# Rebalancing duplicate-edge comparison between the scalar and vector engines in `build_counts`, and the release condition for reloading key rows

A Trainium2 kernel in raw Bass, reviewed for correctness before it was run.

## The reference

~~~python
import numpy as np
import jax
import jax.numpy as jnp
def _softmax(x, axis=-1):
    return jax.nn.softmax(x, axis=axis)
def _gelu(x):
    return jax.nn.gelu(x, approximate=True)
def _silu(x):
    return jax.nn.silu(x)
def _sigmoid(x):
    return jax.nn.sigmoid(x)
def _layernorm(x, axis=-1, eps=1e-05):
    m = jnp.mean(x, axis=axis, keepdims=True)
    v = jnp.var(x, axis=axis, keepdims=True)
    return (x - m) / jnp.sqrt(v + eps)
def _scatter_add(tgt, idx, src, axis=0):
    return tgt.at[idx].add(src)
def _segment_sum(src, seg, n):
    return jax.ops.segment_sum(src, seg, n)
kernel_name = 'mk_gnn_resnorm_d4_gnn_r32_03b42f'
def setup_inputs(seed: int=0):
    np.random.seed(seed)
    _w = jnp.asarray
    def _rec_inputs():
        import jax
        import jax.numpy as jnp
        _gk = jax.random.key(seed)
        x = -0.0003713 + 1 * jax.random.normal(jax.random.fold_in(_gk, 1), (3125, 128), jnp.float32)
        _s = jax.random.randint(jax.random.fold_in(_gk, 2), (50000,), 0, 3125, jnp.int32)
        _d = jax.random.randint(jax.random.fold_in(_gk, 3), (50000,), 0, 3125, jnp.int32)
        _loop = jnp.arange(3125, dtype=jnp.int32)
        src = jnp.concatenate([_s, _d, _loop])
        dst = jnp.concatenate([_d, _s, _loop])
        _o = jnp.argsort(dst, stable=True)
        src = src[_o]
        dst = dst[_o]
        return (x, src, dst)
    x, src, dst = _rec_inputs()
    def _L0_gnn_setup():
        import jax, jax.numpy as jnp
        import numpy as np
        N_NODES = 3125
        key = jax.random.key(seed)
        k1, k2, k3, k4, k5 = jax.random.split(key, 5)
        in_dim, out_dim = (128, 128)
        x = jax.random.normal(k1, (N_NODES, in_dim), dtype=jnp.float32)
        edge_index = jax.random.randint(k2, (2, 18750), 0, N_NODES, dtype=jnp.int64)
        s = 1.0 / np.sqrt(in_dim)
        W_rel = jax.random.uniform(k3, (out_dim, in_dim), jnp.float32, -s, s)
        W_root = jax.random.uniform(k4, (out_dim, in_dim), jnp.float32, -s, s)
        b_rel = jax.random.uniform(k5, (out_dim,), jnp.float32, -s, s)
        return {'x': x, 'edge_index': edge_index, 'W_rel': W_rel, 'W_root': W_root, 'b_rel': b_rel}
    _L0_gnn_all = _L0_gnn_setup()
    _L0_gnn_in = {k: v for k, v in _L0_gnn_all.items() if k in ('W_rel', 'W_root', 'b_rel')}
    del _L0_gnn_all
    def _L1_gnn_setup():
        import jax, jax.numpy as jnp
        import numpy as np
        N_NODES = 3125
        N_EDGES = 50000
        D_IN = 128
        D_OUT = 128
        key = jax.random.key(seed)
        k1, k2, k3 = jax.random.split(key, 3)
        x = jax.random.normal(k1, (N_NODES, D_IN), dtype=jnp.float32)
        edge_index = jax.random.randint(k2, (2, N_EDGES), 0, N_NODES, dtype=jnp.int32)
        W = jax.random.normal(k3, (D_IN, D_OUT), dtype=jnp.float32) / np.sqrt(D_IN)
        b = jnp.zeros((D_OUT,), dtype=jnp.float32)
        return {'x': x, 'edge_index': edge_index, 'W': W, 'b': b}
    _L1_gnn_all = _L1_gnn_setup()
    _L1_gnn_in = {k: v for k, v in _L1_gnn_all.items() if k in ('W', 'b')}
    del _L1_gnn_all
    def _L2_gnn_setup():
        import jax, jax.numpy as jnp
        import numpy as np
        N_NODES = 50000
        D = 128
        N_EDGES = 25000
        def _gcn_layer(h, W, b, row, col, mask, n_nodes):
            h = h @ W.T + b
            deg = jax.ops.segment_sum(mask.astype(h.dtype), row, num_segments=n_nodes)
            deg_inv_sqrt = jnp.where(deg > 0, jax.lax.rsqrt(jnp.maximum(deg, 1.0)), 0.0)
            norm = deg_inv_sqrt[row] * deg_inv_sqrt[col] * mask.astype(h.dtype)
            msg = norm[:, None] * h[row]
            return jax.ops.segment_sum(msg, col, num_segments=n_nodes)
        key = jax.random.key(seed)
        ks = jax.random.split(key, 9)
        x = jax.random.normal(ks[0], (N_NODES, D), dtype=jnp.float32)
        edge_index = jax.random.randint(ks[1], (2, N_EDGES), 0, N_NODES, dtype=jnp.int64)
        lim = 1.0 / np.sqrt(D)
        params = {}
        for i in range(3):
            params[f'W{i}'] = jax.random.uniform(ks[2 + 2 * i], (D, D), jnp.float32, -lim, lim)
            params[f'b{i}'] = jax.random.uniform(ks[3 + 2 * i], (D,), jnp.float32, -lim, lim)
        return {'x': x, 'edge_index': edge_index, **params}
    _L2_gnn_all = _L2_gnn_setup()
    _L2_gnn_in = {k: v for k, v in _L2_gnn_all.items() if k in ('W0', 'b0', 'W1', 'b1', 'W2', 'b2')}
    del _L2_gnn_all
    def _L3_gnn_setup():
        import jax, jax.numpy as jnp
        import numpy as np
        import math
        N_NODES = 50000
        N_EDGES = 20000
        IN_FEATS = 128
        HEADS = 8
        OUT_FEATS = 16
        D_FF = 4 * IN_FEATS
        def layer_norm(x, g, b, eps=1e-05):
            mu = jnp.mean(x, axis=-1, keepdims=True)
            var = jnp.mean(jnp.square(x - mu), axis=-1, keepdims=True)
            return (x - mu) * jax.lax.rsqrt(var + eps) * g + b
        key = jax.random.key(seed)
        ks = jax.random.split(key, 10)
        s = 0.05
        return {'feat': jax.random.normal(ks[0], (N_NODES, IN_FEATS), jnp.float32), 'src': jax.random.randint(ks[1], (N_EDGES,), 0, N_NODES, jnp.int32), 'dst': jax.random.randint(ks[2], (N_EDGES,), 0, N_NODES, jnp.int32), 'Wq': jax.random.normal(ks[3], (IN_FEATS, HEADS * OUT_FEATS), jnp.float32) * s, 'Wk': jax.random.normal(ks[4], (IN_FEATS, HEADS * OUT_FEATS), jnp.float32) * s, 'Wv': jax.random.normal(ks[5], (IN_FEATS, HEADS * OUT_FEATS), jnp.float32) * s, 'ln1_g': jnp.ones((IN_FEATS,), jnp.float32), 'ln1_b': jnp.zeros((IN_FEATS,), jnp.float32), 'W1': jax.random.normal(ks[6], (IN_FEATS, D_FF), jnp.float32) * s, 'b1': jnp.zeros((D_FF,), jnp.float32), 'prelu_a': jnp.full((D_FF,), 0.25, jnp.float32), 'W2': jax.random.normal(ks[7], (D_FF, IN_FEATS), jnp.float32) * s, 'b2': jnp.zeros((IN_FEATS,), jnp.float32)}
    _L3_gnn_all = _L3_gnn_setup()
    _L3_gnn_in = {k: v for k, v in _L3_gnn_all.items() if k in ('Wq', 'Wk', 'Wv', 'ln1_g', 'ln1_b', 'W1', 'b1', 'prelu_a', 'W2', 'b2')}
    del _L3_gnn_all
    return {'x': x, 'src': src, 'dst': dst, 'L0_gnn_W_rel': _L0_gnn_in['W_rel'], 'L0_gnn_W_root': _L0_gnn_in['W_root'], 'L0_gnn_b_rel': _L0_gnn_in['b_rel'], 'L1_gnn_W': _L1_gnn_in['W'], 'L1_gnn_b': _L1_gnn_in['b'], 'L2_gnn_W0': _L2_gnn_in['W0'], 'L2_gnn_b0': _L2_gnn_in['b0'], 'L2_gnn_W1': _L2_gnn_in['W1'], 'L2_gnn_b1': _L2_gnn_in['b1'], 'L2_gnn_W2': _L2_gnn_in['W2'], 'L2_gnn_b2': _L2_gnn_in['b2'], 'L3_gnn_Wq': _L3_gnn_in['Wq'], 'L3_gnn_Wk': _L3_gnn_in['Wk'], 'L3_gnn_Wv': _L3_gnn_in['Wv'], 'L3_gnn_ln1_g': _L3_gnn_in['ln1_g'], 'L3_gnn_ln1_b': _L3_gnn_in['ln1_b'], 'L3_gnn_W1': _L3_gnn_in['W1'], 'L3_gnn_b1': _L3_gnn_in['b1'], 'L3_gnn_prelu_a': _L3_gnn_in['prelu_a'], 'L3_gnn_W2': _L3_gnn_in['W2'], 'L3_gnn_b2': _L3_gnn_in['b2']}
def reference(x, src, dst, L0_gnn_W_rel, L0_gnn_W_root, L0_gnn_b_rel, L1_gnn_W, L1_gnn_b, L2_gnn_W0, L2_gnn_b0, L2_gnn_W1, L2_gnn_b1, L2_gnn_W2, L2_gnn_b2, L3_gnn_Wq, L3_gnn_Wk, L3_gnn_Wv, L3_gnn_ln1_g, L3_gnn_ln1_b, L3_gnn_W1, L3_gnn_b1, L3_gnn_prelu_a, L3_gnn_W2, L3_gnn_b2):
    import jax
    import jax.numpy as jnp
    def _L0_gnn_ref(x, edge_index, W_rel, W_root, b_rel):
        import jax, jax.numpy as jnp
        import numpy as np
        N_NODES = 3125
        src, dst = (edge_index[0], edge_index[1])
        agg = jax.ops.segment_sum(x[src], dst, num_segments=N_NODES)
        out = agg @ W_rel.T + b_rel + x @ W_root.T
        return out
    def _L1_gnn_ref(x, edge_index, W, b):
        import jax, jax.numpy as jnp
        import numpy as np
        N_NODES = 3125
        N_EDGES = 50000
        D_IN = 128
        D_OUT = 128
        N = x.shape[0]
        src, dst = (edge_index[0], edge_index[1])
        loop = jnp.arange(N, dtype=src.dtype)
        src = jnp.concatenate([src, loop])
        dst = jnp.concatenate([dst, loop])
        deg = jax.ops.segment_sum(jnp.ones(dst.shape, dtype=x.dtype), dst, num_segments=N)
        deg_inv_sqrt = jax.lax.rsqrt(deg)
        norm = deg_inv_sqrt[src] * deg_inv_sqrt[dst]
        h = x @ W
        msg = h[src] * norm[:, None]
        out = jax.ops.segment_sum(msg, dst, num_segments=N)
        return jax.nn.relu(out + b)
    def _L2_gnn_ref(x, edge_index, W0, b0, W1, b1, W2, b2):
        import jax, jax.numpy as jnp
        import numpy as np
        N_NODES = 50000
        D = 128
        N_EDGES = 25000
        def _gcn_layer(h, W, b, row, col, mask, n_nodes):
            h = h @ W.T + b
            deg = jax.ops.segment_sum(mask.astype(h.dtype), row, num_segments=n_nodes)
            deg_inv_sqrt = jnp.where(deg > 0, jax.lax.rsqrt(jnp.maximum(deg, 1.0)), 0.0)
            norm = deg_inv_sqrt[row] * deg_inv_sqrt[col] * mask.astype(h.dtype)
            msg = norm[:, None] * h[row]
            return jax.ops.segment_sum(msg, col, num_segments=n_nodes)
        row, col = (edge_index[0], edge_index[1])
        mask = row != col
        h = x
        for W, b in ((W0, b0), (W1, b1), (W2, b2)):
            h_new = jax.nn.relu(_gcn_layer(h, W, b, row, col, mask, x.shape[0]))
            h = h + h_new
        return h
    def _L3_gnn_ref(feat, src, dst, Wq, Wk, Wv, ln1_g, ln1_b, W1, b1, prelu_a, W2, b2):
        import jax, jax.numpy as jnp
        import numpy as np
        import math
        N_NODES = 50000
        N_EDGES = 20000
        IN_FEATS = 128
        HEADS = 8
        OUT_FEATS = 16
        D_FF = 4 * IN_FEATS
        def layer_norm(x, g, b, eps=1e-05):
            mu = jnp.mean(x, axis=-1, keepdims=True)
            var = jnp.mean(jnp.square(x - mu), axis=-1, keepdims=True)
            return (x - mu) * jax.lax.rsqrt(var + eps) * g + b
        N = feat.shape[0]
        feat_c = jax.lax.stop_gradient(feat)
        q = (feat @ Wq).reshape(N, HEADS, OUT_FEATS)
        k = (feat_c @ Wk).reshape(N, HEADS, OUT_FEATS)
        v = (feat_c @ Wv).reshape(N, HEADS, OUT_FEATS)
        e = jnp.einsum('ehd,ehd->eh', k[src], q[dst]) / math.sqrt(OUT_FEATS * HEADS)
        m = jax.ops.segment_max(e, dst, num_segments=N)
        e_exp = jnp.exp(e - m[dst])
        denom = jax.ops.segment_sum(e_exp, dst, num_segments=N)
        a = e_exp / denom[dst]
        msg = v[src] * a[:, :, None]
        ft2 = jax.ops.segment_sum(msg, dst, num_segments=N)
        rst = ft2.reshape(feat.shape) + feat
        rst = layer_norm(rst, ln1_g, ln1_b)
        h = rst @ W1 + b1
        h = jnp.where(h >= 0, h, prelu_a * h)
        ffn = h @ W2 + b2
        rst = layer_norm(rst + ffn, ln1_g, ln1_b)
        return rst
    edge_index = jnp.stack([src, dst])
    x = _layernorm(x + _L0_gnn_ref(x, edge_index, L0_gnn_W_rel, L0_gnn_W_root, L0_gnn_b_rel), axis=-1)
    x = _layernorm(x + _L1_gnn_ref(x, edge_index, L1_gnn_W, L1_gnn_b), axis=-1)
    x = _layernorm(x + _L2_gnn_ref(x, edge_index, L2_gnn_W0, L2_gnn_b0, L2_gnn_W1, L2_gnn_b1, L2_gnn_W2, L2_gnn_b2), axis=-1)
    x = _layernorm(x + _L3_gnn_ref(x, src, dst, L3_gnn_Wq, L3_gnn_Wk, L3_gnn_Wv, L3_gnn_ln1_g, L3_gnn_ln1_b, L3_gnn_W1, L3_gnn_b1, L3_gnn_prelu_a, L3_gnn_W2, L3_gnn_b2), axis=-1)
    return x
_drawn_inputs = setup_inputs
def setup_inputs(seed=0):
    import zlib
    import numpy as np
    out = dict(_drawn_inputs(seed))
    spreads = {'L1_gnn_b': (0.0, 0.1),
     'L3_gnn_ln1_g': (1.0, 0.2),
     'L3_gnn_ln1_b': (0.0, 0.1),
     'L3_gnn_b1': (0.0, 0.1),
     'L3_gnn_prelu_a': (0.25, 0.6),
     'L3_gnn_b2': (0.0, 0.1)}
    factors = {'L0_gnn_b_rel': 2.787,
     'L2_gnn_b0': 3.089,
     'L2_gnn_b1': 2.734,
     'L2_gnn_b2': 3.235,
     'L3_gnn_Wq': 8.0,
     'L3_gnn_Wk': 8.0}
    for name, (base, spread) in spreads.items():
        noise = np.random.default_rng([zlib.crc32(name.encode()), seed]).standard_normal(out[name].shape)
        drawn = base * np.exp(spread * noise) if base else spread * noise
        out[name] = jnp.asarray(drawn.astype(out[name].dtype))
    for name, factor in factors.items():
        out[name] = (out[name] * factor).astype(out[name].dtype)
    return out
~~~

## The kernel before

This version passed the check below.

Parts that the change does not touch are left out, as marked.

~~~python
from contextlib import ExitStack
import concourse.bass as bass
import numpy as np
from concourse import mybir
ALU = mybir.AluOpType
ACT = mybir.ActivationFunctionType
AX_X = mybir.AxisListType.X
F32 = mybir.dt.float32
BF16 = mybir.dt.bfloat16
I32 = mybir.dt.int32
U32 = mybir.dt.uint32
N = 3125
D = 128
TP = 125
TILES = N // TP
UN = 5
TURNS = TILES // UN
E = 103125
CC = 15
GROUP = TP * CC
GROUPS = E // GROUP
PAIRS = CC * (CC - 1) // 2
SLOTS = 5
HEADS = 8
HD = D // HEADS
TERMS_Q = (1, 1, 2, 2, 1, 3)
TERMS_K = (1, 2, 1, 2, 3, 1)
KR = len(TERMS_Q) * HD
KM = KR + 3
VW = HD + 1
DFF = 4 * D
LATER = 2048.0
DUMP = N * N
BIG = 1.0e30
FMAX = 3.0e38
EPS = 1.0e-5
SCORE_SCALE = float(1.0 / np.sqrt(HD * HEADS))
MMW = 512
ONE_PART = 256.0
assert GROUP * GROUPS == E and GROUPS % SLOTS == 0 and GROUP < LATER
class Steps:
    def __init__(self, engine, semaphore):
        self.engine, self.semaphore = engine, semaphore
        self.count, self.turn, self.per = 0, None, 0
    def loop(self, turn, per):
        self.turn, self.per, self.first = turn, per, self.count
    def end(self, turns):
        assert self.count - self.first == self.per
        self.count = self.first + turns * self.per
        self.turn = None
    def done(self, instruction):
        instruction.then_inc(self.semaphore, 1)
        self.count += 1
        self.engine.wait_ge(self.semaphore, self.count if self.turn is None else self.turn * self.per + self.count)
def program(nc, x, x_t, src, dst, src_columns, dst_columns, ident, own_weight, dump_index, w_rel_t, w_root_t,
            b_rel, w_gcn, b_gcn, w_prop_t, b_prop, wq, wk, wv, ln_g, ln_b, w1, b1, prelu_a, w2, b2, out):
    counts = nc.dram_tensor("edge_counts", (N * N + GROUP, 1), F32).ap()
    counts_rows = counts[0:N * N].rearrange("(s d) o -> s (d o)", d=N)
    keys_dram = nc.dram_tensor("edge_keys", (E,), F32).ap()
    scale_dram = nc.dram_tensor("node_scale", (N,), F32).ap()
    parts_dram = nc.dram_tensor("head_parts", (2, 3, D, N), BF16).ap()
    with ExitStack() as whole:
        def keep(name, shape, dt):
            return whole.enter_context(nc.sbuf_tensor(name, shape, dt))
        node = keep("node", [TP, TILES * D], F32)
        eye = keep("eye", [128, 128], F32)
        ones = keep("ones", [128, 128], F32)
        zeros = keep("zeros", [128, MMW], BF16)
        scattered = whole.enter_context(nc.semaphore("scattered"))
        build_counts(nc, scattered, src, dst, src_columns, dst_columns, ident, x, own_weight, dump_index, counts,
                     counts_rows, keys_dram, node, eye, ones)
        with ExitStack() as graph:
            def hold(name, shape, dt):
                return graph.enter_context(nc.sbuf_tensor(name, shape, dt))
            feat = hold("feat", [D, N], F32)
            in_degree = hold("in_degree", [TP, TILES], F32)
            out_degree = hold("out_degree", [TP, TILES], F32)
            loops = hold("loops", [TP, TILES], F32)
            gcn_scale = hold("gcn_scale", [TP, TILES], F32)
            prop_scale = hold("prop_scale", [TP, TILES], F32)
            prop_scale_row = hold("prop_scale_row", [D, N], F32)
            more = hold("more", [1, 1], I32)
            stats = hold("stats", [TP, TILES, 6], F32)
            rstd = hold("rstd", [TP, 4, TILES], F32)
            w_a = hold("w_a", [D, D], F32)
            w_b = hold("w_b", [D, D], F32)
            w_c = hold("w_c", [D, D], F32)
            w_p = hold("w_p", [D, 3, D], F32)
            b_a = hold("b_a", [1, D], F32)
            b_p = hold("b_p", [1, 3, D], F32)
            b_c = hold("b_c", [TP, D], F32)
            not_eye = hold("not_eye", [TP, TP], F32)
            load_graph_weights(nc, x_t, w_rel_t, w_root_t, b_rel, w_gcn, b_gcn, w_prop_t, b_prop,
                               feat, w_a, w_b, w_c, w_p, b_a, b_p, b_c, zeros, not_eye, eye)
            sums = hold("sums", [D, N], F32)
            aggregated = graph.enter_context(nc.psum_tensor("aggregated", [128, 4096], F32))
            aggregate(nc, "l0", counts_rows, node, aggregated, zeros, eye,
                      degrees=(in_degree, out_degree, loops, ones[0:TP, 0:1]))
            combine_l0(nc, aggregated, sums, feat, node, w_a, w_b, b_a, ones, stats)
            normalise(nc, "n0", node, stats, rstd)
            degree_scales(nc, aggregated, eye, more, in_degree, out_degree, loops, gcn_scale, prop_scale,
                          scale_dram, prop_scale_row)
            aggregate_parts(nc, "l1", counts_rows, node, aggregated, zeros, more, gcn_scale, eye, ALU.add)
            combine_l1(nc, aggregated, sums, node, w_c, b_c, gcn_scale, stats)
            normalise(nc, "n1", node, stats, rstd)
            def places(u, rows, columns):
                return psum_slot(aggregated, u, rows, columns)
            to_features(nc, "tf", node, feat, eye, places)
            for layer in range(3):
                aggregate_parts(nc, f"p{layer}", counts_rows, None, aggregated, zeros, more, prop_scale, not_eye,
                                ALU.mult, project=(feat, w_p[:, layer, :], b_p[:, layer, :], ones))
                add_propagated(nc, f"r{layer}", aggregated, prop_scale_row, feat)
            to_nodes_and_add(nc, feat, node, eye, stats, places)
            normalise(nc, "n2", node, stats, rstd)
        mixed = keep("mixed", [TP, TILES * D], F32)
        with ExitStack() as attention:
            def hold(name, shape, dt):
                return attention.enter_context(nc.sbuf_tensor(name, shape, dt))
            queries = hold("queries", [KM, HEADS, N], BF16)
            keys = hold("keys", [KM, HEADS, N], BF16)
            values = hold("values", [TP, TILES, HEADS, VW], F32)
            project_heads(nc, node, eye, wq, wk, wv, parts_dram, queries, keys, values)
            with ExitStack() as most:
                maxima = most.enter_context(nc.sbuf_tensor("maxima", [TP, TILES, HEADS], F32))
                score_maxima(nc, counts_rows, queries, keys, maxima, eye)
                put_maxima(nc, maxima, queries, eye)
            attend(nc, counts_rows, queries, keys, values, node, mixed, zeros, eye)
        feed_forward(nc, node, mixed, eye, ones, ln_g, ln_b, w1, b1, prelu_a, w2, b2, out)
def sems(ctx, nc, *names):
    taken = [ctx.enter_context(nc.semaphore(n)) for n in names]
    def zero():
        with nc.Block() as block:
            @block.sync
            def _(sp):
                for s in taken:
                    sp.sem_clear(s)
    ctx.callback(zero)
    return taken
def wait_apart(engine, semaphore, value, passed):
    engine.wait_ge(semaphore, value)
    engine.sem_inc(passed, 1)
def tile(a, t, w):
    return a[:, bass.ds(t * w, w)]
def build_counts(nc, scattered, src, dst, src_columns, dst_columns, ident, x, own_weight, dump_index, counts,
                 counts_rows, keys_dram, node, eye, ones):
    ACT_C, ACT_FROM = 6, CC - 4
    MATCH_PLACE = (0, 1, 2, 0, 1)
    with ExitStack() as ctx:
        def sb(name, shape, dt):
            return ctx.enter_context(nc.sbuf_tensor(name, shape, dt))
        flat = E // TP
        zero = sb("zero", [TP, N], F32)
        src_flat = sb("src_flat", [TP, flat], I32)
        dst_flat = sb("dst_flat", [TP, flat], I32)
        key_flat = sb("key_flat", [TP, flat], F32)
        src_sb = sb("src_sb", [TP, GROUPS * CC], I32)
        dst_sb = sb("dst_sb", [TP, GROUPS * CC], I32)
        key = sb("key", [TP, GROUPS * CC], F32)
        offset = sb("offset", [TP, GROUPS, CC], F32)
        weight = sb("weight", [TP, TP], F32)
        dump = sb("dump", [TP, CC], F32)
        key_row = sb("key_row", [TP, SLOTS, GROUP], F32)
        own_match = sb("own_match", [TP, CC, TP], BF16)
        minus_key = sb("minus_key", [TP, GROUPS * CC], F32)
        match = sb("match", [TP, 3, PAIRS, TP], BF16)
        distance = sb("distance", [TP, 2, (CC - ACT_FROM) * TP], F32)
        act_later = sb("act_later", [TP, SLOTS, ACT_C], F32)
        own = sb("own", [TP, SLOTS, CC], F32)
        later = sb("later", [TP, SLOTS, CC], F32)
        total = sb("total", [TP, CC], F32)
        kept = sb("kept", [TP, CC], F32)
        amount = sb("amount", [TP, SLOTS, CC], F32)
        word = sb("word", [TP, SLOTS, CC], U32)
        unit = sb("unit", [TP, 1], BF16)
        psum = ctx.enter_context(nc.psum_tensor("earlier", [128, SLOTS, 512], F32))
        (zero_set, edges_in, consts_in, zeroed, key_set, key_ready, keys_out, index_step, words_free, passed,
         compared, summed, distance_set, act_compared) = sems(
            ctx, nc, "zero_set", "edges_in", "consts_in", "zeroed", "key_set", "key_ready", "keys_out", "index_step",
            "words_free", "counts_passed", "compared", "summed", "distance_set", "act_compared")
        row_in = sems(ctx, nc, *[f"row_in{s}" for s in range(SLOTS)])
        per = 2 * CC - 1
        def pairs(s, c, start, end):
            at = first_pair[c] - c - 1
            return match[:, MATCH_PLACE[s], at + start:at + end, :].rearrange("p k e -> p (k e)")
        first_pair = [c * (2 * CC - 1 - c) // 2 for c in range(CC)]
        block = ctx.enter_context(nc.Block())
        @block.sync
        def _(sp):
            sp.dma_start(src_flat[:, :], src.rearrange("(p n) -> p n", p=TP)).then_inc(edges_in, 16)
            sp.dma_start(dst_flat[:, :], dst.rearrange("(p n) -> p n", p=TP)).then_inc(edges_in, 16)
            sp.dma_start(src_sb[:, :], src_columns).then_inc(edges_in, 16)
            sp.dma_start(dst_sb[:, :], dst_columns).then_inc(edges_in, 16)
            sp.dma_start(weight[:, :], own_weight).then_inc(consts_in, 16)
            sp.dma_start(dump[:, :], dump_index).then_inc(consts_in, 16)
            sp.wait_ge(key_set, 1)
            sp.dma_start(keys_dram.rearrange("(p n) -> p n", p=TP), key_flat[:, :]).then_inc(keys_out, 16)
            sp.wait_ge(keys_out, 16)
            def load_rows(b, s):
                sp.dma_start(key_row[:, s, :], keys_dram[bass.ds(b * GROUP, GROUP)].unsqueeze(0)
                             .broadcast_to([TP, GROUP])).then_inc(row_in[s], 16)
            for s in range(SLOTS):
                load_rows(s, s)
            with sp.Fori(1, GROUPS // SLOTS) as t:
                for s in range(SLOTS):
                    sp.wait_ge(compared, t * (SLOTS * per) + (s + 1 - SLOTS) * per)
                    sp.wait_ge(act_compared, t * (SLOTS * ACT_C) + ((s + 1 - SLOTS) * ACT_C + 2))
                    load_rows(t * SLOTS + s, s)
        @block.scalar
        def _(act):
            act.dma_start(node[:, :].rearrange("p (t d) -> p t d", d=D),
                          x.rearrange("(t p) d -> p t d", p=TP)).then_inc(consts_in, 16)
            act.dma_start(eye[:, :], ident).then_inc(consts_in, 16)
            act.wait_ge(zero_set, 1)
            with act.Fori(0, TILES) as t:
                act.dma_start(counts_rows[bass.ds(t * TP, TP), :], zero[:, :]).then_inc(zeroed, 16)
            act.dma_start(counts[N * N:N * N + GROUP].rearrange("(p c) o -> p (c o)", p=TP),
                          zero[:, 0:CC]).then_inc(zeroed, 16)
            act.wait_ge(consts_in, 64)
            act.wait_ge(key_ready, 5)
            act.sem_inc(act_compared, 2)
            with act.Fori(0, GROUPS // SLOTS) as t:
                for s in range(SLOTS):
                    b = t * SLOTS + s
                    act.wait_ge(row_in[s], t * 16 + 16)
                    act.wait_ge(summed, b + 1)
                    for c in range(ACT_C):
                        n = b * ACT_C + c
                        act.wait_ge(act_compared, n + 1)
                        act.activation(distance[:, c % 2, :], key_row[:, s, ACT_FROM * TP:GROUP], ACT.Abs,
                                       bias=minus_key[:, bass.ds(b * CC + c, 1)]).then_inc(distance_set, 1)
                        act.wait_ge(distance_set, n + 1)
                        act.activation(pairs(s, c, ACT_FROM, CC), distance[:, c % 2, :], ACT.Relu,
                                       bias=ones[0:TP, 0:1], scale=-1.0,
                                       accum_out=act_later[:, s, c:c + 1]).then_inc(act_compared, 1)
        @block.vector
        def _(dve):
            dve.memset(zero[:, :], 0.0).then_inc(zero_set, 1)
            dve.memset(ones[:, :], 1.0).then_inc(key_ready, 1)
            dve.memset(later[:, :, :], 0.0).then_inc(key_ready, 1)
            dve.memset(unit[:, :], 1.0).then_inc(key_ready, 1)
            dve.wait_ge(edges_in, 64)
            dve.scalar_tensor_tensor(out=key_flat[:, :], in0=src_flat[:, :], scalar=float(N), in1=dst_flat[:, :],
                                     op0=ALU.mult, op1=ALU.add).then_inc(key_set, 1)
            dve.scalar_tensor_tensor(out=key[:, :], in0=src_sb[:, :], scalar=float(N), in1=dst_sb[:, :],
                                     op0=ALU.mult, op1=ALU.add).then_inc(key_ready, 1)
            dve.wait_ge(consts_in, 64)
            dve.wait_ge(key_ready, 4)
            dve.tensor_scalar(minus_key[:, :], key[:, :], -1.0, None, ALU.mult).then_inc(key_ready, 1)
            dve.tensor_tensor(offset[:, :, :], key[:, :].rearrange("p (g c) -> p g c", c=CC),
                              dump[:, :].unsqueeze(1).broadcast_to([TP, GROUPS, CC]),
                              ALU.subtract).then_inc(key_ready, 1)
            dve.wait_ge(key_ready, 6)
            step = Steps(dve, index_step)
            def compare(b, s, turn, first=False):
                if not first:
                    dve.wait_ge(compared, b * per)
                dve.wait_ge(row_in[s], turn * 16 + 16)
                dve.wait_ge(summed, b + 1)
                for c in range(CC):
                    one = key[:, bass.ds(b * CC + c, 1)]
                    dve.scalar_tensor_tensor(
                        out=own_match[:, c, :], in0=key_row[:, s, c * TP:(c + 1) * TP], scalar=one,
                        in1=weight[:, :], op0=ALU.is_equal, op1=ALU.mult,
                        accum_out=own[:, s, c:c + 1]).then_inc(compared, 1)
                    if c < CC - 1:
                        end = ACT_FROM if c < ACT_C else CC
                        dve.tensor_scalar(pairs(s, c, c + 1, end), key_row[:, s, (c + 1) * TP:end * TP], one, 0.0, ALU.is_equal, ALU.add,
                                          accum_out=later[:, s, c:c + 1]).then_inc(compared, 1)
            def address(b, s):
                dve.wait_ge(compared, b * per + per)
                dve.wait_ge(words_free, b + 1)
                dve.wait_ge(act_compared, b * ACT_C + (ACT_C + 2))
                step.done(dve.tensor_tensor(later[:, s, 0:ACT_C], later[:, s, 0:ACT_C], act_later[:, s, :], ALU.add))
                step.done(dve.scalar_tensor_tensor(out=total[:, :], in0=later[:, s, :], scalar=LATER, in1=own[:, s, :],
                                                   op0=ALU.mult, op1=ALU.add))
                step.done(dve.scalar_tensor_tensor(out=kept[:, :], in0=total[:, :], scalar=LATER,
                                                   in1=offset[:, bass.ds(b, 1), :].rearrange("p o c -> p (o c)"),
                                                   op0=ALU.is_lt, op1=ALU.mult))
                dve.tensor_copy(amount[:, s, 0:1], own[:, s, 0:1])
                step.done(dve.tensor_tensor(word[:, s, :], kept[:, :], dump[:, :], ALU.add))
                dve.wait_ge(summed, b + 3)
                step.done(dve.tensor_tensor(amount[:, s, 1:CC], psum[0:TP, s, 1:CC], own[:, s, 1:CC], ALU.add))
            compare(0, 0, 0, first=True)
            with dve.Fori(0, GROUPS // SLOTS - 1) as t:
                step.loop(t, SLOTS * 5)
                for s in range(SLOTS):
                    compare(t * SLOTS + (s + 1), (s + 1) % SLOTS, t + (s + 1) // SLOTS)
                    address(t * SLOTS + s, s)
                step.end(GROUPS // SLOTS - 1)
            for b in range(GROUPS - SLOTS, GROUPS):
                if b + 1 < GROUPS:
                    compare(b + 1, (b + 1) % SLOTS, (b + 1) // SLOTS)
                address(b, b % SLOTS)
        @block.tensor
        def _(pe):
            pe.wait_ge(key_ready, 3)
            pe.sem_inc(summed, 2)
            with pe.Fori(0, GROUPS // SLOTS) as t:
                for s in range(SLOTS):
                    pe.wait_ge(compared, t * (SLOTS * per) + (s + 1) * per)
                    pe.wait_ge(act_compared, t * (SLOTS * ACT_C) + ((s + 1) * ACT_C + 2))
                    for later_c in range(1, CC):
                        for c in range(later_c):
                            ins = matmul(pe, psum[0:TP, s, later_c:later_c + 1],
                                         pairs(s, c, later_c, later_c + 1), unit[:, :],
                                         c == 0, c == later_c - 1)
                    ins.then_inc(summed, 1)
        @block.gpsimd
        def _(pool):
            pool.sem_inc(words_free, SLOTS)
            pool.wait_ge(zeroed, 16 * (TILES + 1))
            with pool.Fori(0, GROUPS // SLOTS) as t:
                for s in range(SLOTS):
                    wait_apart(pool, index_step, t * (SLOTS * 5) + (s * 5 + 5), passed)
                    for c in range(CC):
                        pool.indirect_dma_start(
                            counts, bass.IndirectOffsetOnAxis(ap=word[:, s, c:c + 1], axis=0),
                            amount[:, s, c:c + 1], None, compute_op=ALU.add).then_inc(scattered, 16)
                    wait_apart(pool, scattered, t * (SLOTS * CC * 16) + (s + 1) * CC * 16, passed)
                    pool.sem_inc(words_free, 1)
def load_graph_weights(nc, x_t, w_rel_t, w_root_t, b_rel, w_gcn, b_gcn, w_prop_t, b_prop,
                       feat, w_a, w_b, w_c, w_p, b_a, b_p, b_c, zeros, not_eye, eye):
    with ExitStack() as ctx:
        weights_in, = sems(ctx, nc, "weights_in")
        consts_set, = sems(ctx, nc, "consts_set")
        block = ctx.enter_context(nc.Block())
        @block.sync
        def _(sp):
            loads = [(feat[:, :], x_t), (w_a[:, :], w_rel_t), (w_b[:, :], w_root_t), (w_c[:, :], w_gcn),
                     (b_a[:, :], b_rel.unsqueeze(0)), (b_c[:, :], b_gcn.unsqueeze(0).broadcast_to([TP, D]))]
            for layer in range(3):
                loads += [(w_p[:, layer, :], w_prop_t[layer]), (b_p[:, layer, :], b_prop[layer].unsqueeze(0))]
            for to, of in loads:
                sp.dma_start(to, of).then_inc(weights_in, 16)
            sp.wait_ge(weights_in, 16 * len(loads))
        @block.vector
        def _(dve):
            dve.memset(zeros[:, :], 0.0).then_inc(consts_set, 1)
            dve.tensor_scalar(not_eye[:, :], eye[0:TP, 0:TP], -1.0, 1.0, ALU.mult, ALU.add)
def matmul(pe, out, lhs_t, rhs, start, stop):
    return pe.matmul(out, lhs_t, rhs, start=start, stop=stop, skip_group_check=True)
def aggregate(nc, tag, counts_rows, node, aggregated, zeros, eye, degrees=None, scale=None,
              diagonal=None, diagonal_op=None, project=None):
    with ExitStack() as ctx:
        def sb(name, shape, dt):
            return ctx.enter_context(nc.sbuf_tensor(f"{tag}_{name}", shape, dt))
        ring = sb("ring", [TP, UN, N], F32)
        rows = sb("rows", [TP, UN, D], F32)
        column = sb("column", [D, UN, TP], F32)
        scratch = sb("scratch", [TP, UN, TP], F32)
        if degrees:
            column_sums = sb("column_sums", [TP, N], F32)
            spent = sb("spent", [TP, UN, N], BF16)
        ring_in = sems(ctx, nc, *[f"{tag}_ring_in{u}" for u in range(UN)])
        (tile_used, rows_set, ready, columns_set, projected, row_summed, whole_set, degree_done) = sems(
            ctx, nc, *[f"{tag}_{n}" for n in ("tile_used", "rows_set", "ready", "columns_set", "projected",
                                              "row_summed", "whole_set", "degree_done")])
        spare = aggregated[:, 3584:4096]
        degree_sum = spare[0:TP, 0:TILES]
        block = ctx.enter_context(nc.Block())
        @block.sync
        def _(sp):
            def load(j, u):
                sp.dma_start(ring[:, u, :], counts_rows[bass.ds(j * TP, TP), :]).then_inc(ring_in[u], 16)
            with sp.Fori(0, TURNS) as t:
                for u in range(UN):
                    sp.wait_ge(tile_used, t * UN + (u + 1))
                    if degrees:
                        sp.wait_ge(row_summed, t * UN + (u + 1))
                    load(t * UN + u, u)
        @block.vector
        def _(dve):
            if degrees:
                in_degree, out_degree, loops, _ = degrees
                dve.sem_inc(ready, UN)
                dve.memset(column_sums[:, :], 0.0).then_inc(whole_set, 1)
                with dve.Fori(0, TURNS) as t:
                    for u in range(UN):
                        j = t * UN + u
                        dve.wait_ge(ring_in[u], t * 16 + 16)
                        dve.wait_ge(ready, j + 1)
                        dve.wait_ge(whole_set, j + 1)
                        dve.tensor_tensor(column_sums[:, :], column_sums[:, :], ring[:, u, :],
                                          ALU.add).then_inc(whole_set, 1)
                        dve.scalar_tensor_tensor(
                            out=scratch[:, u, :], in0=ring[:, u, bass.ds(j * TP, TP)], scalar=1.0,
                            in1=eye[0:TP, 0:TP], op0=ALU.mult, op1=ALU.mult,
                            accum_out=loops[:, bass.ds(j, 1)]).then_inc(ready, 1)
                dve.wait_ge(degree_done, 1)
                dve.tensor_copy(in_degree[:, :], degree_sum)
            else:
                dve.sem_inc(ready, UN)
                with dve.Fori(0, TURNS) as t:
                    for u in range(UN):
                        j = t * UN + u
                        dve.wait_ge(ring_in[u], t * 16 + 16)
                        block_of = ring[:, u, bass.ds(j * TP, TP)]
                        dve.tensor_tensor(block_of, block_of, diagonal[0:TP, 0:TP],
                                          diagonal_op).then_inc(ready, 1)
        @block.scalar
        def _(act):
# ... lines 402 to 461 left out
def aggregate_parts(nc, tag, counts_rows, node, aggregated, zeros, more, scale, diagonal, diagonal_op, project=None):
    with ExitStack() as ctx:
        def sb(name, shape, dt):
            return ctx.enter_context(nc.sbuf_tensor(f"{tag}_{name}", shape, dt))
# ... lines 466 to 611 left out
SUM_GROUPS = [(g, min(4, TILES - g)) for g in range(0, TILES, 4)]
# ... lines 613 to 618 left out
def combine_l0(nc, aggregated, sums, feat, node, w_rel, w_root, b_rel, ones, stats):
    with ExitStack() as ctx:
        staged = ctx.enter_context(nc.sbuf_tensor("c0_staged", [D, UN, TP], F32))
        column = ctx.enter_context(nc.sbuf_tensor("c0_column", [D, UN, TP], F32))
# ... lines 623 to 664 left out
def combine_l1(nc, aggregated, sums, node, w, b, scale, stats):
    with ExitStack() as ctx:
        staged = ctx.enter_context(nc.sbuf_tensor("c1_staged", [D, UN, TP], F32))
        biased = ctx.enter_context(nc.sbuf_tensor("c1_biased", [TP, UN, D], F32))
# ... lines 669 to 708 left out
def normalise(nc, tag, node, stats, rstd):
    with ExitStack() as ctx:
# ... lines 711 to 714 left out
        SPLIT = 14
# ... lines 716 to 745 left out
def degree_scales(nc, aggregated, eye, more, in_degree, out_degree, loops, gcn_scale, prop_scale, scale_dram, prop_scale_row):
    with ExitStack() as ctx:
        def sb(name):
            return ctx.enter_context(nc.sbuf_tensor(name, [TP, TILES], F32))
# ... lines 750 to 752 left out
        top = ctx.enter_context(nc.sbuf_tensor("ds_top", [TP, 1], F32))
        highest = ctx.enter_context(nc.sbuf_tensor("ds_highest", [1, 1], F32))
        above = ctx.enter_context(nc.sbuf_tensor("ds_above", [1, 1], F32))
# ... lines 756 to 793 left out
def to_features(nc, tag, node, feat, eye, places):
    with ExitStack() as ctx:
        staged = ctx.enter_context(nc.sbuf_tensor(f"{tag}_staged", [TP, UN, D], F32))
# ... lines 797 to 819 left out
def add_propagated(nc, tag, aggregated, prop_scale_row, feat):
    with ExitStack() as ctx:
        gained = ctx.enter_context(nc.sbuf_tensor(f"{tag}_gained", [D, TURNS, UN * TP], F32))
# ... lines 823 to 835 left out
def to_nodes_and_add(nc, feat, node, eye, stats, places):
    with ExitStack() as ctx:
        staged = ctx.enter_context(nc.sbuf_tensor("tn_staged", [D, UN, TP], F32))
# ... lines 839 to 867 left out
def project_heads(nc, node, eye, wq, wk, wv, parts_dram, queries, keys, values):
    with ExitStack() as ctx:
        def sb(name, shape, dt):
            return ctx.enter_context(nc.sbuf_tensor(name, shape, dt))
        W = N // TURNS
        BUFS = 4
# ... lines 874 to 878 left out
        psum = ctx.enter_context(nc.psum_tensor("ph_psum", [128, 4096], F32))
# ... lines 880 to 982 left out
def score_maxima(nc, counts_rows, queries, keys, maxima, eye):
    PIECES, BUFFERS = 4, 3
    W = -(-N // PIECES)
    MASKS = -(-TILES // 4)
    with ExitStack() as ctx:
        def sb(name, shape, dt):
            return ctx.enter_context(nc.sbuf_tensor(name, shape, dt))
# ... lines 990 to 994 left out
        psum = ctx.enter_context(nc.psum_tensor("sm_psum", [128, 4096], F32))
        column_in = sems(ctx, nc, "sm_column_in0", "sm_column_in1")
        turned, mask_set, scored, piece_done, big_set, reduced, passed = sems(
            ctx, nc, "sm_turned", "sm_mask_set", "sm_scored", "sm_piece_done", "sm_big_set",
            "sm_reduced", "sm_passed")
        per = HEADS * PIECES
        def buffer(n):
            at = n % BUFFERS * 1024
# ... lines 1003 to 1017 left out
        def _(pe):
# ... lines 1019 to 1029 left out
            def scores(i, next_slot=None):
                for h in range(HEADS):
                    for c in range(PIECES):
                        n = h * PIECES + c
                        back = 2 if n < 2 else BUFFERS
                        pe.wait_ge(piece_done, i * per + (n + 1 - back + BUFFERS))
                        w = min(W, N - c * W)
                        at = buffer(n)
# ... lines 1038 to 1051 left out
        def _(act):
            act.wait_ge(big_set, 1)
            def mask(i, s, first=False):
                if not first:
                    act.wait_ge(piece_done, (i - 1) * per + BUFFERS)
                for g in range(MASKS):
                    w = (min(4 * g + 4, TILES) - 4 * g) * TP
# ... lines 1059 to 1066 left out
        def _(dve):
# ... lines 1068 to 1070 left out
            def largest(i, s):
                dve.wait_ge(reduced, i + 1)
                dve.wait_ge(mask_set, (i + 1) * MASKS)
                for n in range(per):
                    c = n % PIECES
                    w = min(W, N - c * W)
                    dve.wait_ge(piece_done, i * per + (n - 1 + BUFFERS))
                    wait_apart(dve, scored, i * per + (n + 1), passed)
                    dve.tensor_tensor_reduce(lowered[:, n % 2, 0:w], buffer(n)[:, 0:w], barred[:, s, c * W:c * W + w],
                                             1.0, -FMAX, ALU.subtract, ALU.max,
                                             partial[:, s, n:n + 1]).then_inc(piece_done, 1)
                dve.wait_ge(piece_done, i * per + (per + BUFFERS))
                dve.tensor_reduce(maxima[:, bass.ds(i, 1), :].rearrange("p o h -> p (o h)"),
                                  partial[:, s, :].rearrange("p (h c) -> p h c", c=PIECES), AX_X, ALU.max
# ... lines 1085 to 1089 left out
def put_maxima(nc, maxima, queries, eye):
    with ExitStack() as ctx:
        def sb(name, shape, dt):
            return ctx.enter_context(nc.sbuf_tensor(name, shape, dt))
# ... lines 1094 to 1098 left out
        psum = ctx.enter_context(nc.psum_tensor("pm_psum", [128, 8, 1024], BF16))
# ... lines 1100 to 1143 left out
def attend(nc, counts_rows, queries, keys, values, node, mixed, zeros, eye):
    with ExitStack() as ctx:
        def sb(name, shape, dt):
            return ctx.enter_context(nc.sbuf_tensor(name, shape, dt))
# ... lines 1148 to 1155 left out
        psum = ctx.enter_context(nc.psum_tensor("at_psum", [128, 4096], F32))
        column_in = sems(ctx, nc, "at_column_in0", "at_column_in1")
        query_set, scored, exp_set, weighted, summed, taken_set, turned, shared, step_sem = sems(
            ctx, nc, "at_query_set", "at_scored", "at_exp_set", "at_weighted", "at_summed", "at_taken_set",
            "at_turned", "at_shared", "at_step")
        PLACE = [j % 3 for j in range(TILES - 2)] + [0, 2]
        BACK = [next(k for k in range(1, 4) if k == 3 or PLACE[j - k] == PLACE[j]) for j in range(TILES)]
        AHEAD = 3
        CG = 128 // 4
# ... lines 1165 to 1195 left out
        def _(pe):
# ... lines 1197 to 1202 left out
            def sum_up(i, j, s):
                pe.wait_ge(weighted, i * TILES + (j + 1 + UN))
                for h in range(HEADS):
                    row, at = h % 4 * CG, h // 4 * 128
                    ins = matmul(pe, sums_at(s)[row:row + VW, at:at + TP], values[:, j, h, :],
                                 weights[:, j % UN, h, :], False, True)
                ins.then_inc(summed, 1)
            def turn(i, s):
                pe.wait_ge(taken_set, i + 1)
# ... lines 1212 to 1245 left out
        def _(dve):
            dve.sem_inc(weighted, UN)
            dve.sem_inc(summed, UN)
            dve.sem_inc(shared, 2)
            step = Steps(dve, step_sem)
            def weigh(i, j, s, u):
                dve.wait_ge(exp_set, i * TILES + j + 4)
                dve.wait_ge(summed, i * TILES + j + 1)
                edges = column[:, s, bass.ds(j, 1), :].broadcast_to([TP, HEADS, TP])
                dve.scalar_tensor_tensor(out=weights[:, u, :, :], in0=exps[:, u, :, :], scalar=FMAX, in1=edges,
                                         op0=ALU.min, op1=ALU.mult).then_inc(weighted, 1)
            def take(i, s):
                dve.wait_ge(summed, i * TILES + (TILES + UN))
                dve.tensor_copy(taken[:, :, :], sums_at(s).rearrange("p (k n) -> p k n", k=2)[:, :, 0:TP]
                                ).then_inc(taken_set, 1)
# ... lines 1261 to 1290 left out
def feed_forward(nc, node, mixed, eye, ones, ln_g, ln_b, w1, b1, prelu_a, w2, b2, out):
    with ExitStack() as ctx:
        def sb(name, shape, dt):
            return ctx.enter_context(nc.sbuf_tensor(name, shape, dt))
        CH = DFF // 128
# ... lines 1296 to 1310 left out
        psum = ctx.enter_context(nc.psum_tensor("ff_psum", [128, 4096], F32))
# ... lines 1312 to 1317 left out
        PLACE = (0, 1, 2, 0, 1)
# ... lines 1319 to 1344 left out
        with ExitStack() as inner:
# ... lines 1346 to 1350 left out
            AHEAD = UN - 2
# ... lines 1352 to 1465 left out
_NAMES = ["x", "x_t", "src", "dst", "src_columns", "dst_columns", "ident", "own_weight", "dump_index", "w_rel_t", "w_root_t",
# ... lines 1467 to 1474 left out
def kernel(**inputs):
# ... lines 1476 to 1492 left out
    for name in _NAMES:
        arrays[name] = np.ascontiguousarray(arrays[name])
        a = arrays[name]
        args[name] = nc.dram_tensor(f"in_{name}", a.shape, mybir.dt.from_np(a.dtype), kind="ExternalInput").ap()
    out = nc.dram_tensor("out_nodes", (N, D), F32, kind="ExternalOutput").ap()
# ... lines 1498 to 1501 left out
~~~

## The change

The stage that builds the edge-count matrix compares every column of a 1875-edge group with the later columns, so that duplicate edges are summed once. The change gives the scalar engine a larger share of that comparison: nine leading columns against the last five, instead of six against the last four. It also makes the key-row reload wait on the tensor engine's `summed` count. That one count already implies that both comparing engines have finished with the row.

~~~diff
--- before.py
+++ after.py
@@ -142,9 +142,9 @@
 def tile(a, t, w):
     return a[:, bass.ds(t * w, w)]
 def build_counts(nc, scattered, src, dst, src_columns, dst_columns, ident, x, own_weight, dump_index, counts,
                  counts_rows, keys_dram, node, eye, ones):
-    ACT_C, ACT_FROM = 6, CC - 4
+    ACT_C, ACT_FROM = 9, CC - 5
     MATCH_PLACE = (0, 1, 2, 0, 1)
     with ExitStack() as ctx:
         def sb(name, shape, dt):
             return ctx.enter_context(nc.sbuf_tensor(name, shape, dt))
@@ -201,10 +201,9 @@
             for s in range(SLOTS):
                 load_rows(s, s)
             with sp.Fori(1, GROUPS // SLOTS) as t:
                 for s in range(SLOTS):
-                    sp.wait_ge(compared, t * (SLOTS * per) + (s + 1 - SLOTS) * per)
-                    sp.wait_ge(act_compared, t * (SLOTS * ACT_C) + ((s + 1 - SLOTS) * ACT_C + 2))
+                    sp.wait_ge(summed, t * SLOTS + (s + 1 - SLOTS + 2))
                     load_rows(t * SLOTS + s, s)
         @block.scalar
         def _(act):
             act.dma_start(node[:, :].rearrange("p (t d) -> p t d", d=D),
~~~

## The check

The check is the build for the chip, then a run in the instruction-level simulator with its race detector on. The run must end, and the outputs must be finite and agree with the reference within bounds. The ways it can end:

A. it passes
B. a data race: two accesses to the same memory (SBUF, PSUM or DRAM) that nothing orders, a PSUM bank conflict among them
C. a semaphore race: a wait that different increments can meet, or an increment or clear that is not ordered with a wait and can change what the wait sees
D. deadlock or hang: instructions wait on each other for ever, whether the build finds the cycle, the simulator stops, or the run times out
E. NaN or inf turns up in an output or on the way
F. wrong values: finite, but they differ from the reference by more than the check allows
G. a read of memory that was never written or still holds another tile's data, or an access out of bounds
H. the build refuses the kernel: no space, an operand or instruction that the hardware rules do not allow, or a check of the builder such as low-precision accumulation
I. the chip stops the program with an error

## The review, before the run

**Partition of the pairs.** With `ACT_C = 9` and `ACT_FROM = 10`, ACT writes `pairs(s, c, 10, 15)` for c = 0..8. DVE writes `c+1..10` for those columns and `c+1..15` for c = 9..13. At c = 8 the DVE range is 9..10, one column and not empty. The ranges are disjoint and cover all 105 pairs. DVE still increments `compared` 15 + 14 = 29 times a group, which matches `per`.

**Space.** `distance` grows to 2·625·4 = 5000 bytes per partition and `act_later` to 180. With `match` (78750), `key_row` (37500), `zero` (12500), `node` (12800) and the rest, the total is about 181 KB, which fits.

**Key-row reload.** The load for group b now waits for `summed >= t*SLOTS + (s + 1 - SLOTS + 2)`, which is b − 2. `summed` starts at 2, so groups 0..b−5 have been summed. PE sums group b−5 only after `compared >= (b-4)*29` and `act_compared >= (b-4)*9 + 2`. Every DVE read and every Relu of that group is then complete. Each Abs precedes its Relu through `distance_set`. The order is transitive through PE, so the replacement is sound. No cycle arises, because the reload trails by five groups.

**`match` reuse.** `MATCH_PLACE` repeats at distance two at the nearest (3→5, 4→6). `summed >= b+1` covers groups through b−2. Safe.

**`act_later` reuse.** ACT at group b+5 needs `summed >= b+6`, so group b+3 has been summed. DVE compares b+3 only after `address(b)`, whose steps are all waited for. Safe.

**Other counts.** The `act_compared` thresholds in PE and DVE are all written in terms of `ACT_C`. `distance_set` ends at 495 and `act_compared` at 497. No wait on either of these two mixes sources beyond the initial `sem_inc`.

**Numerics.** Keys stay below 2^24, so `Abs` and `Relu(1 - d)` give exact 0/1 values and exact counts.

**`distance` reuse: least trust.** The buffer is `distance[:, c % 2, :]`, but its guard counts n = b·ACT_C + c: `act.wait_ge(act_compared, n + 1)`. With the initial 2, that wait proves that Relus 0..n−2 are done. It protects a buffer last used at n−2.

With six columns a group, c % 2 equals n % 2 and the guard fits. With nine it does not. In group 0, c = 8 (n = 8) uses half 0. In group 1, c = 0 (n = 9) also uses half 0.

The Abs at n = 9 waits for `act_compared >= 10`, which is 2 + 8. That covers Relus 0..7 and leaves Relu 8 out. Relu 8 reads half 0 while Abs 9 overwrites it.

The other waits before that Abs do not close the gap. `row_in[1]` needs only the first DMA. `summed >= 2` is met by the initial increment; in general `summed >= b+1` reaches only group b−2. `distance_set` orders an Abs before its own Relu, never a Relu before the next Abs. The pattern repeats at all 54 group boundaries.

Only program order on the scalar engine separates the two accesses. This code does not rely on that elsewhere: `own_match`, `scratch` and `lowered` are rotated or waited for on a single engine. The `n + 1` wait itself has no purpose except this write-after-read. A detector that wants a semaphore between pipelined instructions of one engine will report it at the first boundary. If it accepts in-order write-after-read, the kernel passes, since in-order execution gives right values.

A repair is an even `ACT_C`, or waiting for `n + 2` at c = 0.

Chances: A 27%, B 64%, C 3%, D 1%, E 0.5%, F 2%, G 1%, H 1%, I 0.5%.

Forecast: B

## The result

The version failed with a data race.

~~~text
RaceCondition: Single-core race (core 0)
WRITE(distance) without proper synchronization with prior op READ(distance) which is Activation instruction #46, but this WRITE is only synchronized with Activation instructions through #45.
Prior Instruction I-264 : ACT Activation wait:S[distance_set]>=R[Activation_tmp_253] out=[dt.bfloat16@match_set+10625:[[39375, 125], [1, 625]], dt.float32@act_later_set+8:[[45, 125], [1, 1]]] in=[dt.float32@distance_set:[[1250, 125], [1, 625]], dt.float32@ones_set:[[128, 125], [1, 1]], -1, 0] func=ActivationFunctionType.Relu  update:S[act_compared]++1
Current Instruction I-280 : ACT Activation out=[dt.float32@distance_set:[[1250, 125], [1, 625]]] in=[dt.float32@key_row_set+3125:[[9375, 125], [1, 625]], dt.float32@minus_key_set:R[Activation_tmp_278][[825, 125], [1, 1]], 1, 0] func=ActivationFunctionType.Abs  update:S[distance_set]++1
~~~

## The repair

A later version passed the same check. Against the failing version:

~~~diff
--- before.py
+++ after.py
@@ -137,19 +137,19 @@
     ctx.callback(zero)
     return taken
 def wait_apart(engine, semaphore, value, passed):
     engine.wait_ge(semaphore, value)
     engine.sem_inc(passed, 1)
 def tile(a, t, w):
     return a[:, bass.ds(t * w, w)]
 def build_counts(nc, scattered, src, dst, src_columns, dst_columns, ident, x, own_weight, dump_index, counts,
                  counts_rows, keys_dram, node, eye, ones):
-    ACT_C, ACT_FROM = 9, CC - 5
+    ACT_C, ACT_FROM = 8, CC - 5
     MATCH_PLACE = (0, 1, 2, 0, 1)
     with ExitStack() as ctx:
         def sb(name, shape, dt):
             return ctx.enter_context(nc.sbuf_tensor(name, shape, dt))
         flat = E // TP
         zero = sb("zero", [TP, N], F32)
         src_flat = sb("src_flat", [TP, flat], I32)
         dst_flat = sb("dst_flat", [TP, flat], I32)
         key_flat = sb("key_flat", [TP, flat], F32)
~~~

## Why

**The fault.** The change sets `ACT_C, ACT_FROM = 9, CC - 5`. In the scalar engine's loop, the half of the scratch buffer is chosen by `distance[:, c % 2, :]`. The guard before each write counts a different index, `n = b * ACT_C + c`, in `act.wait_ge(act_compared, n + 1)`.

`act_compared` starts at 2 through `act.sem_inc(act_compared, 2)`, and each Relu adds 1. The wait at n therefore proves that Relus 0 to n−2 are complete. That protects a half last used at n−2, so the halves must alternate with n.

With six columns per group, `b * ACT_C` is always even, so `c % 2` equals `n % 2`. With nine, column 8 of one group and column 0 of the next both use half 0, at consecutive n. Column 0 of the next group waits only for Relus through n−2, so the Relu at n−1, which reads that half, is left out.

**The message, counted out.** The prior instruction writes `act_later_set+8`, which is s = 0, c = 8. Its other output, `match_set+10625`, agrees: `first_pair[8]` is 84, so `at` is 75, and (75 + 10)·125 = 10625. The current instruction reads `key_row_set+3125`. That is slot 1 (1875) plus 10·125 (1250), and it has func Abs. Both touch `distance_set` at offset 0, which is half 0.

Suppose the detector's number counts DMAs and activations but not waits or semaphore increments. The scalar engine then issues 2 + 25 + 1 = 28 DMAs, and group 0 adds 18 activations, so #46 is the Relu at n = 8. #45 is the Abs at n = 8, which that Relu's own `distance_set` wait has proved complete. The next Abs waits for `act_compared` to reach 10, which is 2 + 8 and covers only Relus 0 to 7. This fits "only synchronized with Activation instructions through #45", but the numbering rule is inferred.

The waits between the two do not help. `row_in` speaks of a DMA, and `summed >= b + 1` is met at b = 1 by the initial increment of 2.

**The repair.** One value changes: `ACT_C` becomes 8 and `ACT_FROM` stays at `CC - 5`. `b * 8` is even, so `c % 2` equals `n % 2` again, and every write to a half waits for the Relu that last read it. That is a cure of the missing order, not a silenced check. Column 8 moves to the vector engine, whose range for it becomes 9..15, so all 105 pairs stay covered. The other counts follow, because they are written in terms of `ACT_C`.

**What has nothing to do with it.** The new reload condition `sp.wait_ge(summed, t * SLOTS + (s + 1 - SLOTS + 2))` remains in the passing version. `ACT_FROM = CC - 5` also remains.

Keeping nine columns and waiting for `n + 2` at c = 0 would close the same gap (not run).

**Not settled.** The tool stopped at one pair. That the same gap recurs at all 54 group boundaries follows from the arithmetic and was not reported. No output of the failing version is shown.

## On a chip

What is shown does not settle whether a chip would produce wrong values. The Trainium skill (VectorE: DVE Perf Modes) reports stale same-engine reads after a write, including a ScalarE accumulator output used as the next op's scale, but it measures no write that follows an earlier read on one engine, which is the case here. The Abs passes through the same in-order engine behind the Relu, so harm looks unlikely; that is an inference from program order, not a measurement.

## The review in hindsight

The review was right. The deciding step was to set the buffer index beside the counter in its guard: "The buffer is `distance[:, c % 2, :]`, but its guard counts n = b·ACT_C + c". It then worked n = 8 against n = 9 and found that `act_compared >= 10` "covers Relus 0..7 and leaves Relu 8 out". Those are the two instructions the tool names: Relu at s = 0, c = 8 and Abs at s = 1, c = 0.

It also cleared the more conspicuous edit, the new `summed` wait, and the repaired version, which keeps that wait, passed. Its suggested repair, an even `ACT_C`, is of the kind that was made.

One supporting argument is weaker than it looks. The review cites `own_match` as evidence that same-engine ordering is not relied on. In `build_counts` that buffer is only ever written, so its wait guards a write after a write, not a write after a read. The better evidence was the review's other point, that the `n + 1` wait exists only to order a Relu's read before a later Abs. The letter remained open on one question, whether the detector accepts program order for a write after a read on one engine; the run answered no.

## What to carry to other kernels

When a buffer rotates by a loop-local index and its guard counts a running total, check at every boundary of the outer loop that the two agree modulo the number of buffers, or that the guard there still covers the last use of that buffer. A change to the inner trip count can break that agreement without touching either line: six and eight columns keep two halves in step, nine does not. In the failing run the race detector did not accept program order on the scalar engine in place of a semaphore wait for a write after a read, so count the guard even where writer and reader share an engine.
